# Unrolling the runtime loops of the edge-aggregation phase (context and mix turns) on the sync, scalar, tensor and vector engines into build-time loops

A Trainium2 kernel in raw Bass, reviewed for correctness before it was run.

## The reference

~~~python
import numpy as np
import jax
import jax.numpy as jnp
def _softmax(x, axis=-1):
    return jax.nn.softmax(x, axis=axis)
def _gelu(x):
    return jax.nn.gelu(x, approximate=True)
def _silu(x):
    return jax.nn.silu(x)
def _sigmoid(x):
    return jax.nn.sigmoid(x)
def _layernorm(x, axis=-1, eps=1e-05):
    m = jnp.mean(x, axis=axis, keepdims=True)
    v = jnp.var(x, axis=axis, keepdims=True)
    return (x - m) / jnp.sqrt(v + eps)
def _scatter_add(tgt, idx, src, axis=0):
    return tgt.at[idx].add(src)
def _segment_sum(src, seg, n):
    return jax.ops.segment_sum(src, seg, n)
kernel_name = 'mk_gps_d1_gnn_r8_4f2f99'
def setup_inputs(seed: int=0):
    np.random.seed(seed)
    _w = jnp.asarray
    def _rec_inputs():
        import jax
        import jax.numpy as jnp
        _gk = jax.random.key(seed)
        x = -0.0002117 + 1 * jax.random.normal(jax.random.fold_in(_gk, 1), (12500, 256), jnp.float32)
        src = jax.random.randint(jax.random.fold_in(_gk, 2), (200000,), 0, 12500, jnp.int32)
        dst = jax.random.randint(jax.random.fold_in(_gk, 3), (200000,), 0, 12500, jnp.int32)
        _o = jnp.argsort(dst, stable=True)
        src = src[_o]
        dst = dst[_o]
        edge_weight = jax.random.uniform(jax.random.fold_in(_gk, 12), (200000,), jnp.float32, 0.0, 1)
        return (x, src, dst, edge_weight)
    x, src, dst, edge_weight = _rec_inputs()
    def _L0_gnn_setup():
        import jax, jax.numpy as jnp
        import numpy as np
        N_NODES = 12500
        N_EDGES = 400000
        IN_F = 256
        OUT_F = 256
        key = jax.random.key(seed)
        k1, k2, k3, k4, k5, k6 = jax.random.split(key, 6)
        H = jax.random.normal(k1, (N_NODES, IN_F), dtype=jnp.float32)
        row = jax.random.randint(k2, (N_EDGES,), 0, N_NODES)
        col = jax.random.randint(k3, (N_EDGES,), 0, N_NODES)
        edge_index = jnp.stack([row, col], axis=0)
        edge_vals = jax.random.uniform(k4, (N_EDGES,), dtype=jnp.float32)
        stdv = 1.0 / np.sqrt(OUT_F)
        W = jax.random.uniform(k5, (IN_F, OUT_F), dtype=jnp.float32, minval=-stdv, maxval=stdv)
        b = jax.random.uniform(k6, (OUT_F,), dtype=jnp.float32, minval=-stdv, maxval=stdv)
        return {'H': H, 'edge_index': edge_index, 'edge_vals': edge_vals, 'W': W, 'b': b}
    _L0_gnn_all = _L0_gnn_setup()
    _L0_gnn_in = {k: v for k, v in _L0_gnn_all.items() if k in ('W', 'b')}
    del _L0_gnn_all
    def _L0_mix_setup():
        import jax, jax.numpy as jnp
        import numpy as np
        NUM_HEADS = 8
        key = jax.random.key(seed)
        ks = jax.random.split(key, 5)
        B, N, C = (8, 2048, 256)
        x = jax.random.normal(ks[0], (B, N, C), dtype=jnp.float32)
        Wq = jax.random.normal(ks[1], (C, C), dtype=jnp.float32) * 0.02
        Wkv = jax.random.normal(ks[2], (2 * C, C), dtype=jnp.float32) * 0.02
        Wproj = jax.random.normal(ks[3], (C, C), dtype=jnp.float32) * 0.02
        bproj = jnp.zeros((C,), dtype=jnp.float32)
        return {'x': x, 'Wq': Wq, 'Wkv': Wkv, 'Wproj': Wproj, 'bproj': bproj}
    _L0_mix_all = _L0_mix_setup()
    _L0_mix_in = {k: v for k, v in _L0_mix_all.items() if k in ('Wq', 'Wkv', 'Wproj', 'bproj')}
    del _L0_mix_all
    def _L0_ffn_setup():
        import jax, jax.numpy as jnp
        import numpy as np
        D_MODEL = 256
        EXPERT_DIM = 512
        NUM_EXPERTS = 8
        TOP_K = 2
        SEQ_LEN = 256
        BATCH = 2
        key = jax.random.key(seed)
        ks = jax.random.split(key, 8)
        s = 0.02
        x = jax.random.normal(ks[0], (SEQ_LEN, BATCH, D_MODEL), dtype=jnp.float32)
        Wg = jax.random.normal(ks[1], (D_MODEL, NUM_EXPERTS), dtype=jnp.float32) * s
        bg = jax.random.normal(ks[2], (NUM_EXPERTS,), dtype=jnp.float32) * s
        bias = jnp.zeros((NUM_EXPERTS,), dtype=jnp.float32)
        W1 = jax.random.normal(ks[3], (NUM_EXPERTS, D_MODEL, EXPERT_DIM), dtype=jnp.float32) * s
        b1 = jax.random.normal(ks[4], (NUM_EXPERTS, EXPERT_DIM), dtype=jnp.float32) * s
        W2 = jax.random.normal(ks[5], (NUM_EXPERTS, EXPERT_DIM, D_MODEL), dtype=jnp.float32) * s
        b2 = jax.random.normal(ks[6], (NUM_EXPERTS, D_MODEL), dtype=jnp.float32) * s
        return {'x': x, 'Wg': Wg, 'bg': bg, 'bias': bias, 'W1': W1, 'b1': b1, 'W2': W2, 'b2': b2}
    _L0_ffn_all = _L0_ffn_setup()
    _L0_ffn_in = {k: v for k, v in _L0_ffn_all.items() if k in ('Wg', 'bg', 'bias', 'W1', 'b1', 'W2', 'b2')}
    del _L0_ffn_all
    return {'x': x, 'src': src, 'dst': dst, 'edge_weight': edge_weight, 'L0_gnn_W': _L0_gnn_in['W'], 'L0_gnn_b': _L0_gnn_in['b'], 'L0_mix_Wq': _L0_mix_in['Wq'], 'L0_mix_Wkv': _L0_mix_in['Wkv'], 'L0_mix_Wproj': _L0_mix_in['Wproj'], 'L0_mix_bproj': _L0_mix_in['bproj'], 'L0_ffn_Wg': _L0_ffn_in['Wg'], 'L0_ffn_bg': _L0_ffn_in['bg'], 'L0_ffn_bias': _L0_ffn_in['bias'], 'L0_ffn_W1': _L0_ffn_in['W1'], 'L0_ffn_b1': _L0_ffn_in['b1'], 'L0_ffn_W2': _L0_ffn_in['W2'], 'L0_ffn_b2': _L0_ffn_in['b2']}
def reference(x, src, dst, edge_weight, L0_gnn_W, L0_gnn_b, L0_mix_Wq, L0_mix_Wkv, L0_mix_Wproj, L0_mix_bproj, L0_ffn_Wg, L0_ffn_bg, L0_ffn_bias, L0_ffn_W1, L0_ffn_b1, L0_ffn_W2, L0_ffn_b2):
    import jax
    import jax.numpy as jnp
    def _L0_gnn_ref(H, edge_index, edge_vals, W, b):
        import jax, jax.numpy as jnp
        import numpy as np
        N_NODES = 12500
        N_EDGES = 400000
        IN_F = 256
        OUT_F = 256
        HW = H @ W
        row, col = (edge_index[0], edge_index[1])
        msgs = edge_vals[:, None] * HW[col]
        AHW = jax.ops.segment_sum(msgs, row, num_segments=N_NODES)
        return AHW + b
    def _L0_mix_ref(x, Wq, Wkv, Wproj, bproj):
        import jax, jax.numpy as jnp
        import numpy as np
        NUM_HEADS = 8
        B, N, C = x.shape
        h = NUM_HEADS
        d = C // h
        q = jnp.einsum('bnc,oc->bno', x, Wq).reshape(B, N, h, d).transpose(0, 2, 1, 3)
        kv = jnp.einsum('bnc,oc->bno', x, Wkv).reshape(B, N, 2, h, d)
        k = kv[:, :, 0].transpose(0, 2, 1, 3)
        v = kv[:, :, 1].transpose(0, 2, 1, 3)
        q = jax.nn.elu(q) + 1.0
        k = jax.nn.elu(k) + 1.0
        k_sum = k.sum(axis=2)
        D_inv = 1.0 / jnp.maximum(jnp.einsum('bhnd,bhd->bhn', q, k_sum), 1e-06)
        context = jnp.einsum('bhnd,bhne->bhde', k, v)
        attn = jnp.einsum('bhnd,bhde->bhne', q, context) * D_inv[..., None]
        out = attn.transpose(0, 2, 1, 3).reshape(B, N, C)
        out = jnp.einsum('bnc,oc->bno', out, Wproj) + bproj
        return out
    def _L0_ffn_ref(x, Wg, bg, bias, W1, b1, W2, b2):
        import jax, jax.numpy as jnp
        import numpy as np
        D_MODEL = 256
        EXPERT_DIM = 512
        NUM_EXPERTS = 8
        TOP_K = 2
        SEQ_LEN = 256
        BATCH = 2
        x_flat = x.reshape(-1, D_MODEL)
        gate_logits = x_flat @ Wg + bg + bias
        topk_vals, topk_idx = jax.lax.top_k(gate_logits, TOP_K)
        topk_w = jax.nn.softmax(topk_vals, axis=-1)
        combine = (jax.nn.one_hot(topk_idx, NUM_EXPERTS, dtype=x.dtype) * topk_w[..., None]).sum(axis=1)
        h = jax.nn.relu(jnp.einsum('td,edh->teh', x_flat, W1) + b1)
        y = jnp.einsum('teh,ehd->ted', h, W2) + b2
        out = jnp.einsum('ted,te->td', y, combine)
        return out.reshape(x.shape)
    edge_index = jnp.stack([src, dst])
    xn = _layernorm(x, axis=-1)
    x = x + _L0_gnn_ref(xn, edge_index, edge_weight, L0_gnn_W, L0_gnn_b) + _L0_mix_ref(xn[None], L0_mix_Wq, L0_mix_Wkv, L0_mix_Wproj, L0_mix_bproj)[0]
    x = x + _L0_ffn_ref(_layernorm(x, axis=-1)[None], L0_ffn_Wg, L0_ffn_bg, L0_ffn_bias, L0_ffn_W1, L0_ffn_b1, L0_ffn_W2, L0_ffn_b2)[0]
    return x
_drawn_inputs = setup_inputs
def setup_inputs(seed=0):
    import zlib
    import numpy as np
    out = dict(_drawn_inputs(seed))
    spreads = {'L0_mix_bproj': (0.0, 0.1), 'L0_ffn_bias': (0.0, 0.288)}
    factors = {'L0_mix_Wq': 8.0,
     'L0_mix_Wkv': 8.0,
     'L0_mix_Wproj': 8.0,
     'L0_ffn_bg': 7.191,
     'L0_ffn_b1': 22.746,
     'L0_ffn_b2': 6.529}
    for name, (base, spread) in spreads.items():
        noise = np.random.default_rng([zlib.crc32(name.encode()), seed]).standard_normal(out[name].shape)
        drawn = base * np.exp(spread * noise) if base else spread * noise
        out[name] = jnp.asarray(drawn.astype(out[name].dtype))
    for name, factor in factors.items():
        out[name] = (out[name] * factor).astype(out[name].dtype)
    return out
~~~

## The kernel before

This version passed the check below.

Parts that the change does not touch are left out, as marked.

~~~python
from contextlib import ExitStack
from concourse.bass import DynSlice
class Steps:
    def __init__(self, eng, sem):
        self.eng, self.sem, self.base, self.count = eng, sem, 0, 0
    def done(self, instruction):
        instruction.then_inc(self.sem, 1)
        self.count += 1
    def settle(self):
        self.eng.wait_ge(self.sem, self.base + self.count)
    def mark(self):
        return self.base + self.count
    def reach(self, mark):
        self.eng.wait_ge(self.sem, mark)
    def enter(self, turn, per_turn):
        self.before, self.per_turn = self.count, per_turn
        self.base, self.count = turn * per_turn + self.before, 0
    def leave(self, turns):
        assert self.count == self.per_turn, (self.count, self.per_turn)
        self.base, self.count = 0, self.before + turns * self.per_turn
def load_offsets(eng, name, row, first, count, top):
    registers = name if isinstance(name, list) else [eng.alloc_register(f"{name}{i}") for i in range(count)]
    eng.load(registers, row[0:1, first:first + count] if isinstance(first, int) else row[0:1, DynSlice(first, count)])
    return [eng.snap(r, min_val=0, max_val=top) for r in registers]
def gps_layer(nc, x, src, dst, edge_weight, gnn_W, gnn_b, mix_Wq, mix_Wkv, mix_Wproj, mix_bproj,
              ffn_Wg, ffn_bg, ffn_bias, ffn_W1, ffn_b1, ffn_W2, ffn_b2, out):
    import concourse.bass as bass
    from concourse import mybir
    F32, BF16, I32 = mybir.dt.float32, mybir.dt.bfloat16, mybir.dt.int32
    ALU, ACT, AX = mybir.AluOpType, mybir.ActivationFunctionType, mybir.AxisListType.X
    ds = bass.ds
    Offset = bass.IndirectOffsetOnAxis
    P = 128
    N, C = x.shape
    E = src.shape[0]
    KC = C // P
    NB = -(-N // P)
    LAST = N - (NB - 1) * P
    PAIRS = NB // 2
    HEADS, HD = 8, 32
    EXPERTS, _, HID = ffn_W1.shape
    KH = HID // P
    EPS = 1e-5
    NG = -(-E // P)
    GC = 21
    K = -(-NG // GC)
    NGP = K * GC
    SEG = -(-NG // P)
    NCOL = SEG * P
    FULL_SEG = NG // P
    TAIL = NG - FULL_SEG * P
    TAIL_FULL = (E - FULL_SEG * P * P) // P
    TAIL_REST = E - FULL_SEG * P * P - TAIL_FULL * P
    STEP = 3
    M = K // STEP
    GS = STEP * GC
    CG = GC * P
    R = 32
    G8 = 8
    PER = R // G8
    SLOTS = P * R
    PIECES = 4
    PAD = 1 << 14
    assert NB * 2 * (G8 - 1) + CG <= SLOTS and K % STEP == 0 and NCOL >= NGP and M % 5 == 0 and TAIL_REST
    SET, SETS, RING = 4, 4, 8
    TT = -(-((NG * P + NB * (P - 1)) // P) // SET) * SET
    RSEG = -(-TT // P)
    TC = RSEG * P
    LIST = 1 << (TC * P // G8 + SLOTS // G8 - 1).bit_length()
    PART_MAX = 4
    TSETS = TT // SET
    assert (TSETS // SETS + 1) * SETS * SET <= TC and TSETS % SETS
    TURNS_G = TSETS // SETS
    MIX_TURN = PAIRS + 2
    AHEAD_SETS = 5
    MIX_LAST = (MIX_TURN + PAIRS) // 2
    XG = 8
    XGROUPS = -(-NB // XG)
    assert MIX_TURN + 1 + PAIRS < TURNS_G and 2 * PAIRS == NB and MIX_TURN % 2 and RING == 2 * SETS
    TURN = 7
    TB = 2 * TURN
    TURNS = PAIRS // TURN
    TURNS_1 = TURNS * 3 // 7
    HALF_PAIRS = [TURNS_1 * TURN, (TURNS - TURNS_1) * TURN]
    HALF_BEGIN = [0, HALF_PAIRS[0]]
    NBX = 2 * max(HALF_PAIRS)
    CR = C + 4
    BT = C + KH + 4
    UX = [(4 * n * P + EXPERTS * (2 * P - 1)) // (2 * P) for n in HALF_PAIRS]
    UXS = sum(UX)
    GROUPS = UXS // 4
    UNIT_RING = 4
    AHEAD, SPREAD = 12, 42
    assert PAIRS % TURN == 0 and max(UX) <= P and UXS % 4 == 0 and UX[0] % 4 == 1 and KH == 4
    assert KC * HID == KH * C and NB % 4 == 2 and KC == 2 and 4 * C == 1024 and HID == 512
    h_table = nc.dram_tensor("h_table", (NB * P, C), F32, kind="Internal").ap()
    xt_dram = nc.dram_tensor("xt_dram", (PAIRS, P, KC * 2 * P), F32, kind="Internal").ap()
    lists = nc.dram_tensor("lists", (G8 * LIST, G8 * PIECES), BF16, kind="Internal").ap()
    block_dram = nc.dram_tensor("block_dram", (NCOL * P,), BF16, kind="Internal").ap()
    xtile_dram = nc.dram_tensor("xtile_dram", (2, 2, P), I32, kind="Internal").ap()
    x_sorted = [nc.dram_tensor(f"x_sorted{i}", (UX[i] * 2 * P, CR), F32, kind="Internal").ap() for i in range(2)]
    with ExitStack() as whole:
        def sem(name):
            return whole.enter_context(nc.semaphore(name))
        def sb(name, shape, dtype, scope=whole):
            return scope.enter_context(nc.sbuf_tensor(name, shape, dtype))
# ... lines 107 to 177 left out
        LENT = NB // 7 - 3
# ... lines 179 to 182 left out
        past_tile = lent[:, 10 * C + TC:10 * C + TC + TC // 2].bitcast(BF16)
        assert 10 * C + TC + TC // 2 <= 21 * CR
        early = ExitStack()
        iota_n = sb("iota_n", [P, P], F32, early)
        ident_bf = sb("ident_bf", [P, P], BF16, early)
        records = sb("records", [P, TC, 3], I32, early)
        tile_row = sb("tile_row", [1, TC], I32, early)
        gather_stage = sb("gather_stage", [P, RING, SET, 3], I32, early)
        w_cat = sb("w_cat", [P, KC, 3 * C], F32, early)
        wp_t = sb("wp_t", [P, KC, C], F32, early)
        head_mask = sb("head_mask", [P, P], F32, early)
        row_ok = sb("row_ok", [P, 2, P], F32, early)
        bias_row = sb("bias_row", [P, C], F32, early)
        message = sb("message", [P, SETS, SET, C], F32, early)
        lane = sb("lane", [P, 1], F32, early)
        select = sb("select", [P, 2, SET, P], F32, early)
        inputs = ExitStack()
        read_back = sb("read_back", [P, 2, G8, P * PIECES], BF16, inputs)
# ... lines 201 to 250 left out
        bank = [whole.enter_context(nc.psum_tensor(f"bank{i}", [P, 512], F32)) for i in range(8)]
# ... lines 252 to 364 left out
        w1_now = acc_flat[:, fx_end + hid_n + 4 * C:fx_end + hid_n + 4 * C + 2 * KC * HID].rearrange("p (s n) -> p s n", s=2)
        assert fx_end + hid_n + 4 * C + 2 * KC * HID <= 2 * HALF_BEGIN[1] * CR
        fy = acc_flat[:, fx_end + hid_n:fx_end + hid_n + 4 * C].rearrange("p (s j c) -> p s j c", s=2, j=2)
        table_flat = table[:, :, :].rearrange("p e n -> p (e n)")
        block = whole.enter_context(nc.Block())
        LISTED = [64 * len(range(i, K, 4)) for i in range(4)]
        PARTS = [(0, 1), (1, 5), (5, 9), (9, RSEG)]
# ... lines 372 to 379 left out
        BLANK = -(-UX[1] // M)
        N_BLANKS = 2 + 2 * -(-UX[1] // BLANK)
# ... lines 382 to 386 left out
        STORED = [16 * len(range(i, PAIRS, 4)) for i in range(4)]
        N_SOURCE_LOADS, N_EDGE_LOADS = 3, 6
        TURNED = SEG + -(-SEG // 4)
        BANK_BATCHES = 512 // (2 * GS)
        @block.sync
        def _(sp):
# ... lines 393 to 447 left out
            def stage_list(turn, half):
                first_tile = turn * SETS * SET if isinstance(turn, int) else sp.snap(turn * (SETS * SET))
                sp.dma_start(gather_stage[:, half * SETS:(half + 1) * SETS, :, :].rearrange("p s j w -> p (s j) w"),
                             records[:, ds(first_tile, SETS * SET), :]).then_inc(s_list[half], 16)
            for seg in range(RSEG):
                if seg == 2:
# ... lines 454 to 467 left out
            bring_xt(PAIRS - 1, 0)
            bring_xt(0, 1)
            for half in range(2):
                sp.wait_ge(s_agg, half * SETS + SETS)
                stage_list(half + 2, half)
            def bring_x(i, half):
                pair = i * 2 + (half - MIX_TURN - 1)
                if isinstance(pair, int) and pair == PAIRS - 1:
                    sp.wait_ge(s_mix, pair - 1)
                    load_last_pair(sp, x_in[:, half, :, :], s_x_in[half])
                else:
                    if not isinstance(pair, int):
                        sp.wait_ge(s_mix, pair - 1)
                    sp.dma_start(x_in[:, half, :, :], x_pairs[ds(pair, 1), :, :, :].rearrange("a p u c -> p (a u) c")).then_inc(s_x_in[half], 16)
            def stage_turn(i, half, free=None, need=None, pair=None):
                if pair is not None:
                    sp.wait_ge(free, need)
                    bring_xt(pair, half)
                sp.wait_ge(s_agg, i * RING + (half * SETS + SETS - RING))
                stage_list(i * 2 + half, half)
            def stage_context(i, half):
                stage_turn(i, half, s_v_psum, i * 2 + (half - 3), i * 2 + (half - 3))
            def stage_mix(i, half):
                stage_turn(i, half, s_q_psum, i * 2 + (half - MIX_TURN - 2), i * 2 + (half - MIX_TURN - 1))
                bring_x(i, half)
            with sp.Fori(2, MIX_TURN // 2) as i:
                for half in range(2):
                    stage_context(i, half)
            stage_context(MIX_TURN // 2, 0)
            stage_turn(MIX_TURN // 2, 1)
            B1 = MIX_TURN // 2 + 1
            for half in range(2):
                stage_turn(B1, half, s_v_psum, PAIRS, half)
                bring_x(B1, half)
            with sp.Fori(B1 + 1, MIX_LAST) as i:
                for half in range(2):
                    stage_mix(i, half)
            stage_mix(MIX_LAST, 0)
            for t in range(MIX_TURN + 1 + PAIRS, TURNS_G):
                stage_turn(t // 2, t % 2)
            sp.wait_ge(s_agg, TURNS_G * SETS + SETS - RING)
            stage_list(TURNS_G, TURNS_G % 2)
            sp.wait_ge(s_added, TSETS)
            def keep(turn):
                first, end = turn * TB, turn * TB + TB
                if turn < TURNS - 1:
                    sp.dma_start(out[first * P:end * P, :].rearrange("(b p) c -> p b c", p=P),
                                 acc[:, first:end, 0:C]).then_inc(s_kept[turn], 16)
                else:
                    sp.dma_start(out[first * P:(NB - 1) * P, :].rearrange("(b p) c -> p b c", p=P),
                                 acc[:, first:NB - 1, 0:C]).then_inc(s_kept[turn], 16)
                    sp.dma_start(out[(NB - 1) * P:N, :], acc[0:LAST, NB - 1, 0:C]).then_inc(s_kept[turn], 16)
            keep(0)
            sp.dma_start(wg[:, :, :], ffn_Wg.rearrange("(k p) n -> p k n", p=P)).then_inc(s_fin, 16)
            sp.dma_start(gate_b[:, 0, :], ffn_bg.partition_broadcast(P)).then_inc(s_fin, 16)
            sp.dma_start(gate_b[:, 1, :], ffn_bias.partition_broadcast(P)).then_inc(s_fin, 16)
            for turn in range(1, TURNS):
                keep(turn)
            sp.dma_start(w1[:, :, :, :], ffn_W1.rearrange("e (k p) n -> p e k n", p=P)).then_inc(s_w1, 16)
            sp.dma_start(w2[:, :, :, :], ffn_W2.rearrange("e (k p) n -> p e k n", p=P)).then_inc(s_w2, 16)
# ... lines 528 to 541 left out
            x_units = [x_sorted[half].rearrange("(u j p) c -> u p j c", j=2, p=P) for half in range(2)]
            def load_unit(half, unit, u, slot, first=False):
                if not first:
                    sp.wait_ge(s_fxt_psum, u - UNIT_RING + 1)
                    sp.wait_ge(s_marked, u - UNIT_RING + 1)
                sp.dma_start(fx[:, slot, :, :], x_units[half][ds(unit, 1), :, :, :].rearrange("a p j c -> p (a j) c")).then_inc(s_fx[slot], 16)
            sp.wait_ge(s_sent[0], 4 * HALF_PAIRS[0] * 16)
            for u in range(UNIT_RING):
# ... lines 550 to 552 left out
            load_experts(1)
            with sp.Fori(1, UX[0] // 4) as m:
                for slot in range(4):
                    load_unit(0, sp.snap(m * 4 + slot), m * 4 + slot, slot)
            load_unit(0, UX[0] - 1, UX[0] - 1, 0)
            sp.wait_ge(s_sent[1], 4 * HALF_PAIRS[1] * 16)
            for slot in range(1, 4):
                load_unit(1, slot - 1, UX[0] - 1 + slot, slot)
            with sp.Fori(UX[0] // 4 + 1, GROUPS) as m:
                for slot in range(4):
                    load_unit(1, sp.snap(m * 4 + (slot - UX[0])), m * 4 + slot, slot)
        @block.gpsimd
        def _(pool):
# ... lines 566 to 645 left out
            def gather_set(slot):
                pass_gate()
                for j in range(SET):
                    pool.indirect_dma_start(
                        out=message[:, slot % SETS, j, :], out_offset=None, in_=h_table,
                        in_offset=Offset(ap=gather_stage[:, slot, j, 0:1], axis=0)).then_inc(s_message[slot % SETS], 16)
            for slot in range(RING):
                pool.wait_ge(s_list[slot // SETS], 16)
                if slot >= SETS:
                    pool.wait_ge(s_agg, slot - SETS + 1)
                gather_set(slot)
            with pool.Fori(1, TSETS // RING) as i:
                for slot in range(RING):
                    pool.wait_ge(s_list[slot // SETS], i * 16 + 16)
                    pool.wait_ge(s_agg, i * RING + (slot - SETS + 1))
                    gather_set(slot)
            for slot in range(TSETS % RING):
                k = TSETS // RING * RING + slot
                pool.wait_ge(s_list[slot // SETS], TSETS // RING * 16 + 16)
                pool.wait_ge(s_agg, k - SETS + 1)
                gather_set(slot)
# ... lines 667 to 710 left out
            for u in range(UX[0]):
# ... lines 712 to 714 left out
                add_unit(u, u % 2, u % UNIT_RING)
            assert sent == sends
            for slot in range(1, 4):
                add_unit(UX[0] - 1 + slot, slot % 2, slot)
            with pool.Fori(UX[0] // 4 + 1, GROUPS) as m:
                for slot in range(4):
                    add_unit(m * 4 + slot, slot % 2, slot)
            pool.wait_ge(s_y_out, 32 * UXS)
        @block.scalar
        def _(act):
# ... lines 725 to 851 left out
            for seg in range(RSEG):
# ... lines 853 to 856 left out
                               bank[4 + seg % 2][:, :].rearrange("p (c t) -> p t c", c=PIECES), ACT.Copy).then_inc(s_back_out, 1)
                if seg == 1:
                    act.wait_ge(s_late, 3)
                if seg == 6:
                    copy_weights()
                for piece in range(2 * seg - 2, 2 * seg):
                    if 0 <= piece < NB // 7:
                        fill_acc(piece)
            def split_k(unit, first=False):
                act.wait_ge(s_k_psum, unit + 1)
                if not first:
                    act.wait_ge(s_k, unit)
                act.activation(exp_kq[:, :], bank[4][:, :], ACT.Exp)
                act.activation(relu_kq[:, :], bank[4][:, :], ACT.Relu).then_inc(s_k_split, 1)
                act.wait_ge(s_v_psum, unit + 1)
                if not first:
                    act.wait_ge(s_ctx, unit)
                made = bank[5][:, :].rearrange("p (u h c) -> p u h c", u=2, h=KC)
                if first:
                    act.activation(v_sb[:, 0, :, 0:P], made[:, 0, :, :], ACT.Copy)
                    act.activation(v_sb[:, 1, :, 0:P], made[:, 1, :, :], ACT.Identity, scale=row_ok[:, 1, 0:1]).then_inc(s_v, 1)
                else:
                    act.activation(v_sb[:, :, :, 0:P], made, ACT.Copy).then_inc(s_v, 1)
            act.wait_ge(s_late, 2)
            split_k(0, first=True)
            with act.Fori(1, PAIRS) as unit:
                split_k(unit)
            def split_q(g, first=False):
                act.wait_ge(s_q_psum, g + 1)
                if first:
                    act.wait_ge(s_k, PAIRS)
                else:
                    act.wait_ge(s_qn, g)
                act.activation(exp_kq[:, :], bank[4][:, :], ACT.Exp)
                act.activation(relu_kq[:, :], bank[4][:, :], ACT.Relu).then_inc(s_q_split, 1)
            split_q(0, first=True)
            with act.Fori(1, PAIRS) as g:
                split_q(g)
            def root(turn):
                act.wait_ge(s_var, turn + 1)
                act.activation(rstd[:, turn * TB:turn * TB + TB], row_mean[:, turn * TB:turn * TB + TB, 1], ACT.Sqrt,
                               bias=eps_col[:, :]).then_inc(s_std, 1)
            def gate_copies(half):
                first, end = HALF_BEGIN[half], HALF_BEGIN[half] + HALF_PAIRS[half]
                def copy_logits(g):
                    act.wait_ge(s_logit_psum, g + 1)
                    if g >= 4:
                        act.wait_ge(s_gate, g - 3)
                    act.activation(logit_t[:, g % 4, :], bank[3 + 3 * (g % 2)][0:EXPERTS, 0:2 * P], ACT.Copy).then_inc(s_logit, 1)
                for g in range(first, end):
                    act.wait_ge(s_xt_psum, PAIRS + g + 1)
                    if g >= 2:
                        act.wait_ge(s_logit_psum, g - 1)
                    act.activation(fxn_t[:, g % 2, :, :].rearrange("p k n -> p (k n)"), bank[g % 2][:, :], ACT.Identity).then_inc(s_xt, 1)
                    if g > first:
                        copy_logits(g - 1)
                    if g % TURN == 2 and g // TURN + 1 < TURNS:
                        root(g // TURN + 1)
                copy_logits(end - 1)
            def softmax_exp(half):
                act.wait_ge(s_route, half * 2 + 1)
                blocks = slice(HALF_BEGIN[half] * 2, (HALF_BEGIN[half] + HALF_PAIRS[half]) * 2)
# ... lines 919 to 943 left out
            group(0, first=True)
            with act.Fori(1, UX[0] // 4) as m:
                group(m)
            act.wait_ge(s_xtile_row[1], 16)
            with act.Fori(UX[0] // 4, GROUPS) as m:
                group(m)
        @block.tensor
        def _(pe):
# ... lines 952 to 1084 left out
            def aggregate(k, slot, first=False):
# ... lines 1086 to 1090 left out
                if not (first and slot < 2):
                    pe.wait_ge(s_added, k - 1)
                for j in range(SET):
                    ps = bank[(slot % 2) * 2 + j // 2][:, (j % 2) * C:(j % 2 + 1) * C]
                    last = nc.tensor.matmul(ps, select[:, slot % 2, j, :], message[:, slot % SETS, j, :], start=True, stop=True)
# ... lines 1096 to 1106 left out
            for seg in range(RSEG):
# ... lines 1108 to 1118 left out
                if RSEG - 1 - AHEAD_SETS <= seg < RSEG - 1:
                    if seg == RSEG - 1 - AHEAD_SETS:
                        pe.wait_ge(s_wt, 4)
                    aggregate(seg - (RSEG - 1 - AHEAD_SETS), seg - (RSEG - 1 - AHEAD_SETS), True)
            for k in range(AHEAD_SETS, RING):
                aggregate(k, k, True)
            pe.wait_ge(s_back_out, RSEG)
# ... lines 1126 to 1143 left out
                                                    start=(first and u == 0 and h == 0), stop=True, skip_group_check=True)
                last.then_inc(s_ctx, 1)
            def aggregate_turn(i, half, first=False):
                for s in range(SETS):
                    slot = half * SETS + s
                    aggregate(i * RING + slot, slot, first)
                    yield s
            def context_turn(i, half, first=False):
                unit = i * 2 + (half - 2)
                for s in aggregate_turn(i, half):
                    if s == 0:
                        pe.wait_ge(s_xt_in[half], i * 16)
                        if not first:
                            pe.wait_ge(s_k_split, unit)
                        project_kv(half, bank[4], 0, s_k_psum)
                    elif s == 1:
                        if not first:
                            pe.wait_ge(s_v, unit)
                        project_kv(half, bank[5], C, s_v_psum)
                    elif s == 3:
                        pe.wait_ge(s_k, unit + 1)
                        pe.wait_ge(s_v, unit + 1)
                        context(first)
            context_turn(1, 0, first=True)
            context_turn(1, 1)
            with pe.Fori(2, MIX_TURN // 2) as i:
                for half in range(2):
                    context_turn(i, half)
            context_turn(MIX_TURN // 2, 0)
            for s in aggregate_turn(MIX_TURN // 2, 1):
                if s == 0:
                    pe.wait_ge(s_mixw, 1)
                    for h in range(KC):
                        last = nc.tensor.transpose(bank[4][:, h * P:(h + 1) * P], ctx[:, h, :], ident[:, :])
                    last.then_inc(s_mixw_psum, 1)
                elif s == 2:
                    pe.wait_ge(s_mixw, 2)
                    for h in range(KC):
                        last = nc.tensor.matmul(bank[5][:, h * C:(h + 1) * C], ctx_t[:, h, :], wp_t[:, h, :],
                                                start=True, stop=True)
                    last.then_inc(s_mixw_psum, 1)
            def mix_turn(i, half, first=False):
                g = i * 2 + (half - MIX_TURN - 1)
                for slot in aggregate_turn(i, half):
                    if slot == 0:
                        pe.wait_ge(s_xt_in[half], i * 16 - 16 * half)
                        if first:
                            pe.wait_ge(s_mixw, 2)
                        else:
                            pe.wait_ge(s_q_split, g)
                        for o in range(KC):
# ... lines 1195 to 1199 left out
                    elif slot == 2:
                        pe.wait_ge(s_q, g + 1)
                        if first:
                            pe.wait_ge(s_mixw, 3)
                        else:
                            pe.wait_ge(s_qn, g)
                        for h in range(KC):
                            last = nc.tensor.matmul(bank[5][:, h * C:(h + 1) * C], ksum[:, h, :], act_kq[:, h * C:(h + 1) * C],
                                                    start=True, stop=True)
                        last.then_inc(s_den, 1)
                    elif slot == 3:
                        pe.wait_ge(s_qn, g + 1)
                        if not first:
                            pe.wait_ge(s_mix_added, g)
                        pe.wait_ge(s_x_in[half], i * 16 + (16 - 16 * (MIX_TURN // 2 + 1)) + (32 if isinstance(g, int) and g == PAIRS - 1 else 0))
                        for u in range(2):
                            nc.tensor.matmul(bank[6][:, u * C:(u + 1) * C], ident[:, :], x_in[:, half, u, :], start=True, stop=False)
                            for h in range(KC):
                                last = nc.tensor.matmul(bank[6][:, u * C:(u + 1) * C],
                                                        act_kq[:, h * C + u * P:h * C + (u + 1) * P], mix_w[:, h, :],
                                                        start=False, stop=(h == KC - 1))
                        last.then_inc(s_mix, 1)
            B1 = MIX_TURN // 2 + 1
            mix_turn(B1, 0, first=True)
            mix_turn(B1, 1)
            with pe.Fori(B1 + 1, MIX_LAST) as i:
                for half in range(2):
                    mix_turn(i, half)
            mix_turn(MIX_LAST, 0)
            for k in range((MIX_TURN + 1 + PAIRS) * SETS, TSETS):
                aggregate(k, k % RING)
            pe.wait_ge(s_fin, 48)
            def f_transpose(g):
                pe.wait_ge(s_fxn, g + 1)
                if g >= 2:
                    pe.wait_ge(s_xt, PAIRS + g - 1)
                for k in range(KC):
                    for u in range(2):
                        last = nc.tensor.transpose(bank[g % 2][:, (k * 2 + u) * P:(k * 2 + u + 1) * P],
                                                   acc[:, g * 2 + u, k * P:(k + 1) * P], ident[:, :])
                last.then_inc(s_xt_psum, 1)
            def gate(g):
                pe.wait_ge(s_xt, PAIRS + g + 1)
                if g >= 2:
                    pe.wait_ge(s_logit, g - 1)
                for k in range(KC):
                    last = nc.tensor.matmul(bank[3 + 3 * (g % 2)][0:EXPERTS, 0:2 * P], wg[:, k, :], fxn_t[:, g % 2, k, :],
                                            start=(k == 0), stop=(k == KC - 1))
                last.then_inc(s_logit_psum, 1)
            def gate_back(g):
                turn, j = g // TURN, g % TURN
# ... lines 1251 to 1306 left out
            def down(u, slot, expert, first=False):
# ... lines 1308 to 1314 left out
                last.then_inc(s_fy_psum, 1)
            def experts_of(name, first, count):
                return load_offsets(pe, name, xtile_row[:, 0, :], first, count, (EXPERTS - 1) * KC * HID)
            expert_registers = [pe.alloc_register(f"expert_{i}") for i in range(5)]
            def group(m, last=False):
# ... lines 1320 to 1332 left out
            for u in range(4):
# ... lines 1334 to 1337 left out
                if u:
                    down(u - 1, (u - 1) % 2, e[u - 1], first=u < 3)
            with pe.Fori(1, UX[0] // 4) as m:
                group(m)
            pe.wait_ge(s_xtile_row[1], 16)
            with pe.Fori(UX[0] // 4, GROUPS - 1) as m:
                group(m)
            group(GROUPS - 1, last=True)
        @block.vector
        def _(dve):
            steps = Steps(dve, s_dve)
            V = nc.vector
# ... lines 1350 to 1361 left out
            def ranks_and_words():
                H = P // 2
# ... lines 1364 to 1549 left out
            WORD_STEPS = 512 // (2 * GS)
# ... lines 1551 to 1595 left out
            def add_set(slot, blocks):
                for j in range(SET):
                    to = acc_flat[:, ds(blocks[j], C)]
                    ps = bank[(slot % 2) * 2 + j // 2][:, (j % 2) * C:(j % 2 + 1) * C]
                    added = V.tensor_tensor(to, to, ps, ALU.add)
                    if j < SET - 1:
                        steps.done(added)
                        steps.settle()
                added.then_inc(s_added, 1)
            block_registers = [dve.alloc_register(f"block{j}") for j in range(SET)]
            def set_turn(k, slot, i, first=False):
                dve.wait_ge(s_list[slot // SETS], i * 16 + 16)
                for j in range(SET):
                    made = select_tile(slot, j)
                made.then_inc(s_select, 1)
                if not first:
                    blocks = load_offsets(dve, block_registers, tile_row, k * SET - SET, SET, (NB - 1) * CR)
                    if not (isinstance(k, int) and k == 1):
                        dve.wait_ge(s_added, k - 1)
                    dve.wait_ge(s_agg, k)
                    add_set((slot - 1) % RING, blocks)
            for nth, (a, b) in enumerate(PARTS):
                dve.wait_ge(s_back_out, b)
# ... lines 1619 to 1651 left out
                elif nth == 2:
                    for k in range(2, AHEAD_SETS):
                        set_turn(k, k, 0)
            for k in range(AHEAD_SETS, RING):
                set_turn(k, k, 0)
            def block_stats(first_block, j):
                steps.done(V.bn_stats(stats[:, j, :], acc[:, first_block + j, 0:C]))
            def gather_stats(first_block):
# ... lines 1660 to 1664 left out
                V.tensor_copy(row_mean[:, ds(first_block, TB), :], turn_stats[:, :, :]).then_inc(s_var, 1)
            def invert_std(nth, first_block, count, n):
                dve.wait_ge(s_std, nth)
                r = rstd[:, ds(first_block, count)]
                steps.done(V.reciprocal(r, r))
                steps.settle()
                steps.done(V.tensor_tensor(n, r, r, ALU.mult))
                steps.settle()
                steps.done(V.scalar_tensor_tensor(n, row_mean[:, ds(first_block, count), 1], EPS, n, ALU.add, ALU.mult))
                steps.settle()
                steps.done(V.tensor_scalar(n, n, -0.5, 1.5, ALU.mult, ALU.add))
# ... lines 1676 to 1680 left out
                    b = g * 2 + u
                    last = V.tensor_scalar(acc[:, b, 0:C], acc[:, b, 0:C], row_mean[:, b, 0:1], rstd[:, b:b + 1], ALU.subtract, ALU.mult)
                last.then_inc(s_fxn, 1)
            dve.wait_ge(s_late, 3)
            dve.wait_ge(s_acc_made, NB // 7)
            steps.done(V.memset(v_sb[:, :, :, P:P + 2], 1.0))
            steps.settle()
            dve.wait_ge(s_tile_row, -(-TC // 512))
            def plain_turn(i, half):
                for s in range(SETS):
                    slot = half * SETS + s
                    set_turn(i * RING + slot, slot, i)
                    yield s
            def activate(into, signal):
                V.scalar_tensor_tensor(into, exp_kq[:, :], 1.0, relu_kq[:, :], ALU.min, ALU.add).then_inc(signal, 1)
            def context_turn(i, half, first=False):
                unit = i * 2 + (half - 2)
                for slot in plain_turn(i, half):
                    if slot == 2:
                        dve.wait_ge(s_k_split, unit + 1)
                        if not first:
                            dve.wait_ge(s_ctx, unit)
                        activate(act_kq[:, :], s_k)
            context_turn(1, 0, first=True)
            context_turn(1, 1)
            CONTEXT = RING * (SET - 1)
            with dve.Fori(2, MIX_TURN // 2) as i:
                steps.enter(i - 2, CONTEXT)
                for half in range(2):
                    context_turn(i, half)
                steps.leave(MIX_TURN // 2 - 2)
            context_turn(MIX_TURN // 2, 0)
            for slot in plain_turn(MIX_TURN // 2, 1):
                if slot == 0:
                    dve.wait_ge(s_ctx, PAIRS)
                    for h in range(KC):
                        at = h * (P + 1)
                        steps.done(V.tensor_tensor(ctx[:, h, :], head_mask[:, :], bank[7][:, at:at + P], ALU.mult))
                        steps.done(V.tensor_scalar(ksum[:, h, :], head_mask[:, :], bank[7][:, at + P:at + P + 1], None, ALU.mult))
                    steps.settle()
                    V.engine_nop().then_inc(s_mixw, 1)
                elif slot == 2:
                    dve.wait_ge(s_mixw_psum, 1)
                    V.tensor_copy(ctx_t[:, :, :].rearrange("p h c -> p (h c)"), bank[4][:, 0:KC * P]).then_inc(s_mixw, 1)
                elif slot == 3:
                    dve.wait_ge(s_mixw_psum, 2)
                    V.tensor_copy(mix_w[:, :, :].rearrange("p k c -> p (k c)"), bank[5][:, :]).then_inc(s_mixw, 1)
            def add_mix(g, k):
                pair = acc[:, ds(g * 2, 2), 0:C]
                dve.wait_ge(s_mix, g + 1)
                dve.wait_ge(s_added, k)
                V.tensor_tensor(pair, pair, bank[6][:, :].rearrange("p (u c) -> p u c", u=2), ALU.add).then_inc(s_mix_added, 1)
                dve.wait_ge(s_mix_added, g + 1)
            def mix_turn(i, half, first=False):
                g = i * 2 + (half - MIX_TURN - 1)
                for slot in plain_turn(i, half):
                    if slot == 0 and not first:
                        add_mix(g - 1, i * RING + half * SETS)
                    elif slot == 2:
                        dve.wait_ge(s_q_split, g + 1)
                        if not first:
                            dve.wait_ge(s_mix, g)
                        activate(act_kq[:, :], s_q)
                    elif slot == 3:
                        dve.wait_ge(s_den, g + 1)
                        steps.done(V.tensor_scalar(exp_kq[:, :], bank[5][:, :], 1e-6, None, ALU.max))
                        steps.settle()
                        steps.done(V.reciprocal(relu_kq[:, :], exp_kq[:, :]))
                        steps.settle()
                        V.tensor_tensor(act_kq[:, :], act_kq[:, :], relu_kq[:, :], ALU.mult).then_inc(s_qn, 1)
            B1 = MIX_TURN // 2 + 1
            mix_turn(B1, 0, first=True)
            mix_turn(B1, 1)
            MIX = CONTEXT + 2 * 2
            with dve.Fori(B1 + 1, MIX_LAST) as i:
                steps.enter(i - (B1 + 1), MIX)
                for half in range(2):
                    mix_turn(i, half)
                steps.leave(MIX_LAST - (B1 + 1))
            mix_turn(MIX_LAST, 0)
            end = MIX_TURN + 1 + PAIRS
            for slot in plain_turn(end // 2, end % 2):
                if slot == 0:
                    add_mix(PAIRS - 1, end * SETS)
            for k in range((end + 1) * SETS, TSETS):
                set_turn(k, k % RING, k // RING)
            dve.wait_ge(s_added, TSETS - 1)
            dve.wait_ge(s_agg, TSETS)
            add_set((TSETS - 1) % 2, load_offsets(dve, block_registers, tile_row, TT - SET, SET, (NB - 1) * CR))
            dve.wait_ge(s_added, TSETS)
            def invert_turn(turn):
                invert_std(turn + 2, turn * TB, TB, newton_turn[:, :])
            def read_logits(turn, half):
                dve.wait_ge(s_gate, turn * TURN + TURN)
                V.tensor_copy(logits[:, turn * TB - 2 * HALF_BEGIN[half]:turn * TB - 2 * HALF_BEGIN[half] + TB, :].rearrange("p b e -> p (b e)"),
                              bank[2 + 5 * (turn % 2)][:, 0:TB * EXPERTS]).then_inc(s_gate_read, 1)
            def gate_turn(turn, half, read=True):
                dve.wait_ge(s_kept[turn], 32 if turn == TURNS - 1 else 16)
                for j in range(TURN):
                    normalise(turn * TURN + j)
                    if read and j == 3:
                        read_logits(turn - 1, half)
                    if turn < TURNS - 1 and j < 3:
                        for b in range(j * 5, min(j * 5 + 5, TB)):
# ... lines 1785 to 1916 left out
            def finish(u, slot, ring, expert, marked, first=False):
# ... lines 1918 to 1927 left out
                last.then_inc(s_fy, 1)
            def experts_of(registers, first, count):
                return load_offsets(dve, registers, xtile_row[:, 1, :], first, count, (EXPERTS - 1) * BT)
            expert_registers = [dve.alloc_register(f"expert_{i}") for i in range(5)]
            e = experts_of(expert_registers[0:4], 0, 4)
# ... lines 1933 to 1937 left out
            def group(m):
# ... lines 1939 to 1944 left out
                return e
            with dve.Fori(1, UX[0] // 4) as m:
                group(m)
            dve.wait_ge(s_xtile_row[1], 16)
            with dve.Fori(UX[0] // 4, GROUPS - 1) as m:
                group(m)
            e = group(GROUPS - 1)
            finish(UXS - 1, 1, 3, e[4], UXS)
_INS = ["x", "src", "dst", "edge_weight", "L0_gnn_W", "L0_gnn_b", "L0_mix_Wq", "L0_mix_Wkv", "L0_mix_Wproj",
        "L0_mix_bproj", "L0_ffn_Wg", "L0_ffn_bg", "L0_ffn_bias", "L0_ffn_W1", "L0_ffn_b1", "L0_ffn_W2", "L0_ffn_b2"]
def kernel(**inputs):
    import numpy as np
    import concourse.bacc as bacc
    from concourse import mybir
    from concourse.bass_utils import run_bass_kernel_spmd
    nc = bacc.Bacc("TRN2", target_bir_lowering=False, num_devices=1)
    arrays, args = {}, []
    for name in _INS:
        a = np.ascontiguousarray(inputs[name])
        arrays[f"in_{name}"] = a
        args.append(nc.dram_tensor(f"in_{name}", a.shape, mybir.dt.from_np(a.dtype), kind="ExternalInput").ap())
    out = nc.dram_tensor("out", inputs["x"].shape, mybir.dt.float32, kind="ExternalOutput").ap()
# ... lines 1967 to 1969 left out
~~~

## The change

The aggregation phase interleaves neighbour aggregation with the linear-attention context and mix work. It used to run its steady state in `Fori` loops on four engines. This version writes those turns out with Python `range`, so every wait value, pair index and tile offset in them becomes a build-time constant and no loop branch remains in them. The `enter`/`leave` bookkeeping in `Steps`, which modelled runtime trips for the vector engine's own semaphore, is no longer needed and is removed. The order of work on each engine is meant to stay the same.

~~~diff
--- before.py
+++ after.py
@@ -11,14 +11,8 @@
     def mark(self):
         return self.base + self.count
     def reach(self, mark):
         self.eng.wait_ge(self.sem, mark)
-    def enter(self, turn, per_turn):
-        self.before, self.per_turn = self.count, per_turn
-        self.base, self.count = turn * per_turn + self.before, 0
-    def leave(self, turns):
-        assert self.count == self.per_turn, (self.count, self.per_turn)
-        self.base, self.count = 0, self.before + turns * self.per_turn
 def load_offsets(eng, name, row, first, count, top):
     registers = name if isinstance(name, list) else [eng.alloc_register(f"{name}{i}") for i in range(count)]
     eng.load(registers, row[0:1, first:first + count] if isinstance(first, int) else row[0:1, DynSlice(first, count)])
     return [eng.snap(r, min_val=0, max_val=top) for r in registers]
@@ -489,18 +483,18 @@
                 stage_turn(i, half, s_v_psum, i * 2 + (half - 3), i * 2 + (half - 3))
             def stage_mix(i, half):
                 stage_turn(i, half, s_q_psum, i * 2 + (half - MIX_TURN - 2), i * 2 + (half - MIX_TURN - 1))
                 bring_x(i, half)
-            with sp.Fori(2, MIX_TURN // 2) as i:
+            for i in range(2, MIX_TURN // 2):
                 for half in range(2):
                     stage_context(i, half)
             stage_context(MIX_TURN // 2, 0)
             stage_turn(MIX_TURN // 2, 1)
             B1 = MIX_TURN // 2 + 1
             for half in range(2):
                 stage_turn(B1, half, s_v_psum, PAIRS, half)
                 bring_x(B1, half)
-            with sp.Fori(B1 + 1, MIX_LAST) as i:
+            for i in range(B1 + 1, MIX_LAST):
                 for half in range(2):
                     stage_mix(i, half)
             stage_mix(MIX_LAST, 0)
             for t in range(MIX_TURN + 1 + PAIRS, TURNS_G):
@@ -878,9 +872,9 @@
                 else:
                     act.activation(v_sb[:, :, :, 0:P], made, ACT.Copy).then_inc(s_v, 1)
             act.wait_ge(s_late, 2)
             split_k(0, first=True)
-            with act.Fori(1, PAIRS) as unit:
+            for unit in range(1, PAIRS):
                 split_k(unit)
             def split_q(g, first=False):
                 act.wait_ge(s_q_psum, g + 1)
                 if first:
@@ -889,9 +883,9 @@
                     act.wait_ge(s_qn, g)
                 act.activation(exp_kq[:, :], bank[4][:, :], ACT.Exp)
                 act.activation(relu_kq[:, :], bank[4][:, :], ACT.Relu).then_inc(s_q_split, 1)
             split_q(0, first=True)
-            with act.Fori(1, PAIRS) as g:
+            for g in range(1, PAIRS):
                 split_q(g)
             def root(turn):
                 act.wait_ge(s_var, turn + 1)
                 act.activation(rstd[:, turn * TB:turn * TB + TB], row_mean[:, turn * TB:turn * TB + TB, 1], ACT.Sqrt,
@@ -1165,9 +1159,9 @@
                         pe.wait_ge(s_v, unit + 1)
                         context(first)
             context_turn(1, 0, first=True)
             context_turn(1, 1)
-            with pe.Fori(2, MIX_TURN // 2) as i:
+            for i in range(2, MIX_TURN // 2):
                 for half in range(2):
                     context_turn(i, half)
             context_turn(MIX_TURN // 2, 0)
             for s in aggregate_turn(MIX_TURN // 2, 1):
@@ -1221,9 +1215,9 @@
                         last.then_inc(s_mix, 1)
             B1 = MIX_TURN // 2 + 1
             mix_turn(B1, 0, first=True)
             mix_turn(B1, 1)
-            with pe.Fori(B1 + 1, MIX_LAST) as i:
+            for i in range(B1 + 1, MIX_LAST):
                 for half in range(2):
                     mix_turn(i, half)
             mix_turn(MIX_LAST, 0)
             for k in range((MIX_TURN + 1 + PAIRS) * SETS, TSETS):
@@ -1702,14 +1696,11 @@
                             dve.wait_ge(s_ctx, unit)
                         activate(act_kq[:, :], s_k)
             context_turn(1, 0, first=True)
             context_turn(1, 1)
-            CONTEXT = RING * (SET - 1)
-            with dve.Fori(2, MIX_TURN // 2) as i:
-                steps.enter(i - 2, CONTEXT)
+            for i in range(2, MIX_TURN // 2):
                 for half in range(2):
                     context_turn(i, half)
-                steps.leave(MIX_TURN // 2 - 2)
             context_turn(MIX_TURN // 2, 0)
             for slot in plain_turn(MIX_TURN // 2, 1):
                 if slot == 0:
                     dve.wait_ge(s_ctx, PAIRS)
@@ -1750,14 +1741,11 @@
                         V.tensor_tensor(act_kq[:, :], act_kq[:, :], relu_kq[:, :], ALU.mult).then_inc(s_qn, 1)
             B1 = MIX_TURN // 2 + 1
             mix_turn(B1, 0, first=True)
             mix_turn(B1, 1)
-            MIX = CONTEXT + 2 * 2
-            with dve.Fori(B1 + 1, MIX_LAST) as i:
-                steps.enter(i - (B1 + 1), MIX)
+            for i in range(B1 + 1, MIX_LAST):
                 for half in range(2):
                     mix_turn(i, half)
-                steps.leave(MIX_LAST - (B1 + 1))
             mix_turn(MIX_LAST, 0)
             end = MIX_TURN + 1 + PAIRS
             for slot in plain_turn(end // 2, end % 2):
                 if slot == 0:
~~~

## The check

The check is the build for the chip, then a run in the instruction-level simulator with its race detector on. The run must end, and the outputs must be finite and agree with the reference within bounds. The ways it can end:

A. it passes
B. a data race: two accesses to the same memory (SBUF, PSUM or DRAM) that nothing orders, a PSUM bank conflict among them
C. a semaphore race: a wait that different increments can meet, or an increment or clear that is not ordered with a wait and can change what the wait sees
D. deadlock or hang: instructions wait on each other for ever, whether the build finds the cycle, the simulator stops, or the run times out
E. NaN or inf turns up in an output or on the way
F. wrong values: finite, but they differ from the reference by more than the check allows
G. a read of memory that was never written or still holds another tile's data, or an access out of bounds
H. the build refuses the kernel: no space, an operand or instruction that the hardware rules do not allow, or a check of the builder such as low-precision accumulation
I. the chip stops the program with an error

## The review, before the run

Constants: NB = 98, PAIRS = 49, TSETS = 415, TURNS_G = 103, MIX_TURN = 51, B1 = 26, MIX_LAST = 50. The unrolled trips are i = 2..24 (context) and i = 27..49 (mix), the same ranges as before. What changes is the type: `i`, `unit`, `g`, `pair` and `k` are now Python ints. Any branch on `isinstance(..., int)` can therefore take its other arm.

**`isinstance` tests in the visible code**
- `set_turn`: `if not (isinstance(k, int) and k == 1)`. In the loops k is at least 16, so the wait on `s_added` stays. Safe.
- `stage_list`: an int gives a static `first_tile`. Safe.
- `load_offsets`: an int gives a static slice, a form already used by the peeled turns. Safe.
- PE `mix_turn`: `32 if isinstance(g, int) and g == PAIRS - 1`. The loop reaches only g = 47, so no extra 32 is added. Safe.
- `bring_x`: `if not isinstance(pair, int): sp.wait_ge(s_mix, pair - 1)`. The loop's pairs 2..47 are now ints and not 48, so this wait is no longer emitted. It used to be skipped only for pairs 0 and 1, whose buffers were fresh.

**x_in, with numbers**
- Let t = 2i + half. SP loads pair t-52 into `x_in[:, half]`, over pair t-54. PE reads pair t-54 in turn t-2 under `slot == 3`, in `nc.tensor.matmul(bank[6]..., ident, x_in[:, half, u, :], ...)`. That group ends with `last.then_inc(s_mix, 1)`.
- The first case is t = 54 (i = 27, half = 0), where pair 2 replaces pair 0.
- SP's remaining waits come from `stage_turn`. One is `s_q_psum >= 1`, which pair 0's q projection meets in slot 0 of turn 52.
- The other is `s_agg >= 27*8 + 4 - 8 = 212`, met by set 211, the last aggregate of turn 52.
- `aggregate_turn` issues the aggregate and only then yields, so the mix matmul of pair 0 comes after set 211 in PE order. Before it, PE still waits for `s_qn`, `s_mix_added` (when not first) and `s_x_in`.
- Nothing SP waits on lies behind that matmul, so the DMA of pair 2 is unordered with the read of pair 0.
- The overlap is also real in time. After set 211's selection is signalled, DVE still has set 210's four adds, a 512-column max, a reciprocal and a multiply before `s_qn`. The 256 KiB load needs only a few microseconds.
- SP also never observes that pair 0's own load has landed, so the two DMAs into one buffer are unordered. The Trainium skill's page on DMA says that sharing a queue does not order two DMAs' writes.
- The same fact exposes `s_x_in[0]`: PE's wait for 16 can overlap increments of the second load. That is a semaphore race as a side effect. The buffer conflict arises as soon as the second write starts, before its increment.

**Other buffers and counts**
- xt buffers: `stage_turn` still waits unconditionally with `sp.wait_ge(free, need)`. Safe.
- `gather_stage`: `s_agg >= 4t-4` covers the turn being replaced. Safe.
- Banks 4 and 5, `exp_kq`, `relu_kq`, `act_kq`, `v_sb`: the waits depend on `first`, not on type, and are unchanged.
- Bank 6: `s_mix_added >= g` guards reuse; `add_mix` still drains it one turn later. Safe.
- `s_dve`: `Steps` now counts statically. Per trip there are 24 steps (context) or 28 (mix), the totals `leave` added. No visible caller of `enter` or `leave` remains.
- `s_x_in` totals: 24 loads give 384 for half 0; the last pair waits for 800 + 16 - 416 + 32 = 432. Consistent.
- Build: ints already pass through every helper in the peeled turns, so more instructions of the same form should be accepted.
- Deadlock: waits are only removed and increments are the same.
- Numerics: unchanged apart from the overwritten x rows.

The least trusted place is `bring_x` in SP's mix loop. The read-versus-overwrite conflict on `x_in` should be reported before any value comparison.

Chances: A 4%, B 73%, C 14%, D 1%, E 1%, F 3%, G 1%, H 3%, I 0%.

Forecast: B.

## The result

The version failed with a data race.

~~~text
RaceCondition: Single-core race (core 0)
WRITE(x_in) without proper synchronization with prior op WRITE(x_in) that updates s_x_in0 to 16, but this WRITE only waited on s_x_in0 >= 0. Both are SDMA packets (numbered per (queue, engine) ring, over the whole run, in the order their producers registered them): prior is packets on HWDGE queue of SP (qSPDynamicHW) engines 0,1,2,3,4,5,6,7,8,9,10,11,12,13,14,15 (#232 on engine 0); current is packets on HWDGE queue of SP (qSPDynamicHW) engines 0,1,2,3,4,5,6,7,8,9,10,11,12,13,14,15 (#238 on engine 0): same ring (engine 0), but no packet from #232 up to (not including) #238 carries DMB or WB, an [cut]
Prior Instruction I-497 :  SP DMACopy out=[dt.float32@x_in_set:[[1024, 128], [256, 2], [1, 256]]] in=[dt.float32@in_x_set:[[256, 128], [32768, 2], [1, 256]]] queue=qSPDynamicHW mode=Copy oob_is_err=True cce_op=AluOpType.bypass single_packet=False ant_dge_precooked=True  update:S[s_x_in0]+=16
Current Instruction I-507 :  SP DMACopy out=[dt.float32@x_in_set:[[1024, 128], [256, 2], [1, 256]]] in=[dt.float32@in_x_set+131072:[[256, 128], [32768, 2], [1, 256]]] queue=qSPDynamicHW mode=Copy oob_is_err=True cce_op=AluOpType.bypass single_packet=False ant_dge_precooked=True  update:S[s_x_in0]+=16
~~~

## The repair

A later version passed the same check. Against the failing version:

~~~diff
--- before.py
+++ after.py
@@ -464,19 +464,19 @@
             for half in range(2):
                 sp.wait_ge(s_agg, half * SETS + SETS)
                 stage_list(half + 2, half)
             def bring_x(i, half):
                 pair = i * 2 + (half - MIX_TURN - 1)
                 if isinstance(pair, int) and pair == PAIRS - 1:
                     sp.wait_ge(s_mix, pair - 1)
                     load_last_pair(sp, x_in[:, half, :, :], s_x_in[half])
                 else:
-                    if not isinstance(pair, int):
+                    if pair >= 2:
                         sp.wait_ge(s_mix, pair - 1)
                     sp.dma_start(x_in[:, half, :, :], x_pairs[ds(pair, 1), :, :, :].rearrange("a p u c -> p (a u) c")).then_inc(s_x_in[half], 16)
             def stage_turn(i, half, free=None, need=None, pair=None):
                 if pair is not None:
                     sp.wait_ge(free, need)
                     bring_xt(pair, half)
                 sp.wait_ge(s_agg, i * RING + (half * SETS + SETS - RING))
                 stage_list(i * 2 + half, half)
             def stage_context(i, half):
~~~

## Why

**The fault.** `bring_x` decides whether to wait by asking whether the pair number is a Python int:

`if not isinstance(pair, int):`
`sp.wait_ge(s_mix, pair - 1)`

Under `with sp.Fori(B1 + 1, MIX_LAST) as i:` the pair was a run-time value, so the wait was emitted for every trip. The int case covered the two peeled calls, pairs 0 and 1, which are the first `bring_x` loads into each half of `x_in`. With `for i in range(B1 + 1, MIX_LAST):` the pair is an int on every trip. The wait therefore vanishes for pairs 2 to 47, whose halves are already in use. The last pair, 48, has its own branch and keeps its wait.

**The two writes in the message.** One pair is 2 × 128 × 256 = 65536 elements. The prior DMA reads `in_x_set` at offset 0, which is pair 0. The current one reads at +131072, which is pair 2. Both write `x_in[:, 0]`.

Pair 0 is loaded by `bring_x(B1, half)` in turn 52 (i = 26, half 0). Pair 2 is loaded in turn 54 (i = 27, half 0).

Between the two loads SP waits only in `stage_turn`:
- Turn 53 waits for `s_v_psum >= 49` and `s_agg >= 208`.
- Turn 54 waits for `s_q_psum >= 1` and `s_agg >= 27*8 + 4 - 8 = 212`.

PE looks at `s_x_in[0]` for pair 0 only under `slot == 3` of turn 52. `aggregate_turn` issues set 211 before it yields that slot. Both `s_q_psum >= 1` and `s_agg >= 212` can thus be met while PE has not yet observed that pair 0 landed. Hence the tool's "only waited on s_x_in0 >= 0".

The numbering agrees. After I-497 come a wait, the xt load, a wait, the list load and the x load, and then the same five again, which ends at I-507. This takes `bring_xt` as one instruction; its body is left out. There is no room in that count for a wait on `s_mix`.

The ring does not supply the order either: the message says that no packet between #232 and #238 carries a barrier.

**The repair.** `if pair >= 2:` asks the real question, whether an earlier pair occupied this half. All pairs are ints now, so the wait is back for pairs 2 to 47.

For pair 2 it is `s_mix >= 1`, raised by the `last.then_inc(s_mix, 1)` that closes pair 0's mix matmuls. PE issues those after waiting for `s_x_in[0] >= 26*16 + 16 - 416 = 16`. One wait therefore orders the new load after the old load has landed and after the old data has been read. It is a cure, not a silenced check.

**What has nothing to do with it.** The repair changes that one line. The other unrolled loops on the sync, scalar, tensor and vector engines, and the removal of `enter` and `leave`, stand unchanged in the version that passed.

**What stays open.** The message names only the write-write pair. By the code, the matmul's read of pair 0 was just as unordered with the load of pair 2, and PE's wait on `s_x_in[0]` could be met by increments of either load. No run reported those two. No run shows what the output values would have been.

## On a chip

Yes, it can do harm: pair 2's rows may replace pair 0's in `x_in` before the mix matmul reads them, so wrong rows of x would be added to the result, with the same exposure for each later pair through 47. This rests on the code, where PE still waits for `s_qn` after SP's last wait is met, and on the Trainium skill's page on DMA, which says that only the full completion semaphore, not a shared queue, orders a later DMA behind an earlier one. No chip run is shown.

## The review in hindsight

The review found the fault and chose the right letter. The deciding step was to treat the unrolling as a change of type and to search for every `isinstance` test. That led to "The loop's pairs 2..47 are now ints and not 48, so this wait is no longer emitted." It then closed the other way out with numbers: `s_agg >= 212` is met by set 211, which PE issues before the mix matmul of the same turn.

Its first case, pair 2 over pair 0 in turn 54, is exactly the pair in the tool's message.

One flaw is real but small. Its closing line named "The read-versus-overwrite conflict on `x_in`" as the one to be reported, whereas the tool named the two DMA writes. The review had that conflict too: "SP also never observes that pair 0's own load has landed". Its claim that the overlap is "real in time" rests on an estimate that no run confirms; a missing order was enough for the race detector.

## What to carry to other kernels

When a run-time loop is unrolled at build time, its index changes type, so look up every `isinstance` test or similar branch on the index in the helpers it reaches. A test that uses the type to mean "peeled first trip" can silently drop waits; state the real condition, such as `pair >= 2` for a two-deep buffer. Then check that each reload of a buffer that another engine reads still has a wait that follows both the last read and the landing of the earlier load, since the writes of two DMAs on one queue are not ordered by the queue.
